# A change to a kernel

A Trainium2 kernel in raw Bass. Each change is traced through the code before it is run; then its result is given, and at the end why.

## The inputs

The reference program's inputs, by name, type and shape:

~~~text
x: float32 [4, 512, 128]
ctx_1024: float32 [4, 77, 128]
condB_tau: float32 [4]
fside_BxS2_0: float32 [4, 77]
condB_pt: float32 [4]
_lenS2: int32 [4]
L0_xcond_Wq: float32 [128, 128]
L0_xcond_bq: float32 [128]
L0_xcond_Wk: float32 [128, 128]
L0_xcond_bk: float32 [128]
L0_xcond_Wv: float32 [128, 128]
L0_xcond_bv: float32 [128]
L0_xcond_Wo: float32 [128, 128]
L0_xcond_bo: float32 [128]
L0_ffn_ln_gamma: float32 [128]
L0_ffn_ln_beta: float32 [128]
L0_ffn_Wr: float32 [8, 128]
L0_ffn_W12: float32 [8, 1024, 128]
L0_ffn_W3: float32 [8, 128, 512]
L1_xcond_Wq: float32 [128, 128]
L1_xcond_bq: float32 [128]
L1_xcond_Wk: float32 [128, 128]
L1_xcond_bk: float32 [128]
L1_xcond_Wv: float32 [128, 128]
L1_xcond_bv: float32 [128]
L1_xcond_Wo: float32 [128, 128]
L1_xcond_bo: float32 [128]
L1_ffn_w1: float32 [512, 128]
L1_ffn_conv_w: float32 [512, 1, 3]
L1_ffn_conv_b: float32 [512]
L1_ffn_w2: float32 [128, 512]
L2_xcond_W_a: float32 [128, 128]
L2_xcond_W_c: float32 [128, 256]
L2_ffn_Wqkv: float32 [6, 128, 3072]
L2_ffn_q_scale: float32 [6, 64]
L2_ffn_k_scale: float32 [6, 64]
L2_ffn_Wo: float32 [6, 1024, 128]
L2_ffn_ln_g: float32 [6, 128]
L2_ffn_ln_b: float32 [6, 128]
L2_ffn_W1: float32 [6, 128, 682]
L2_ffn_b1: float32 [6, 682]
L2_ffn_W2: float32 [6, 341, 128]
L2_ffn_b2: float32 [6, 128]
L3_xcond_Wq: float32 [128, 128]
L3_xcond_bq: float32 [128]
L3_xcond_Wk: float32 [128, 128]
L3_xcond_bk: float32 [128]
L3_xcond_Wv: float32 [128, 128]
L3_xcond_bv: float32 [128]
L3_xcond_Wo: float32 [128, 128]
L3_xcond_bo: float32 [128]
L3_ffn_Wg: float32 [8, 128]
L3_ffn_W1: float32 [8, 128, 512]
L3_ffn_b1: float32 [8, 512]
L3_ffn_W2: float32 [8, 512, 128]
L3_ffn_b2: float32 [8, 128]
~~~

## The kernel

This version passes the check below. Parts that the changes do not touch are left out, as marked.

~~~python
from contextlib import ExitStack
from itertools import chain
import numpy as np
import concourse.bass as bass
from concourse import mybir
F32 = mybir.dt.float32
# ... lines 7 to 12 stand in the diff
B, S, D, L = 4, 512, 128, 77
NT = B * S // 128
H = 16
# ... lines 16 to 28 left out
def view(ap, pat, **k):
    return ap.rearrange(pat, **k)
# ... lines 31 to 39 left out
        self.sem, self.n = sem, 0
# ... lines 41 to 46 left out
        self.K, self.base = K, {}
# ... lines 48 to 52 left out
    def at(self, event, n):
        return self.K.s[event], self.base[event] + n
class Memory:
# ... lines 56 to 58 left out
        self.ps = ctx.enter_context(nc.psum_tensor("ps", [128, 8, 512], F32))
        self.at = 0
    def words(self, n):
        a = self.at
        self.at += n
        assert self.at <= self.words_in_all, self.at
        return self.mem[:, a:a + n]
    def tile3(self, a, b):
        return view(self.words(a * b), "p (a b) -> p a b", a=a)
    def tile4(self, a, b, c):
        return view(self.words(a * b * c), "p (a b c) -> p a b c", a=a, b=b)
class Kernel:
    def __init__(self, nc, ctx, d, kept, slots, out):
# ... lines 72 to 74 left out
        self.ps = m.ps
        self.v, self.a, self.p = (Steps(self.s[n]) for n in ("vector_step", "scalar_step", "gpsimd_step"))
        words, tile3, tile4 = m.words, m.tile3, m.tile4
        self.X = tile3(NT, D)
        self.XN = tile3(NT, D)
        self.xT = tile3(B, 34 + S)
        self.ident = words(128)
# ... lines 82 to 88 left out
        self.identb = words(64).bitcast(BF16)
        self.maskb = view(words(512).bitcast(BF16), "p (m c) -> p m c", m=2)
        self.rotc = tile4(4, 2, 64)
        self.rots = tile4(4, 2, 64)
# ... lines 93 to 106 left out
        self.WgT = words(E)
        self.l2 = [dict(Wqkv=words(3072), Wo=tile3(8, 128), qs=tile3(2, 64)) for _ in range(2)]
# ... lines 109 to 115 stand in the diff
        self.xweights("1")
        self.xw["3"] = self.xw["0"]
# ... lines 118 to 126 left out
        words = self.m.words
# ... lines 128 to 134 left out
        sem = self.s["xw" + n]
# ... lines 136 to 139 left out
    def load_l2(self, e, i):
        w, sem, d = self.l2[i % 2], self.s[f"l2_{i % 2}"], self.d
        e.dma_start(w["Wqkv"], d["Wqkv"][i]).then_inc(sem, 16)
        e.dma_start(w["Wo"], d["L2Wo"][i]).then_inc(sem, 16)
# ... lines 144 to 147 left out
        w, sem, d = self.l2f, self.s["l2f"], self.d
# ... lines 149 to 174 left out
        for _ in range(3):
# ... lines 176 to 184 left out
    def norm_steps(self, e, src, dst, b, event, ready=None, before_write=None, twice=False):
# ... lines 186 to 200 left out
        for _ in self.root_steps(e, rs[:, c], self.va[:, c], self.rt[:, c], eps=(mv[:, c, 1], 1e-5), twice=twice):
# ... lines 202 to 206 left out
        for i in g:
            e.tensor_scalar(dst[:, i, :], src[:, i, :], mv[:, i, 0:1], rs[:, i:i + 1],
                            ALU.subtract, ALU.mult).then_inc(event, 1)
# ... lines 210 to 216 left out
        X = self.X
# ... lines 218 to 224 left out
    for sem, value in ends:
        e.wait_ge(sem, value)
class Prologue:
    def __init__(self, K):
        self.K = K
        self.delta = Delta(K, "delta", K.late)
        self.ends = [(K.s["first_cleared"], 4), (K.s["tau_scaled"], 1)]
    def sync(self, e):
        K, d, first = self.K, self.K.d, self.K.s["first"]
        e.dma_start(K.X, d["x"].rearrange("(t p) d -> p t d", p=128)).then_inc(first, 16)
        e.dma_start(K.ident, d["ident"]).then_inc(first, 16)
        e.dma_start(K.ctxT, d["ctxT"]).then_inc(first, 16)
        e.dma_start(K.hm4, d["hm4"]).then_inc(first, 16)
        e.dma_start(K.tauB, d["tau"].partition_broadcast(128)).then_inc(first, 16)
        e.dma_start(K.sel3, d["sel3"]).then_inc(first, 16)
        e.dma_start(K.deltaT[0:L], d["deltaT"]).then_inc(first, 16)
        e.dma_start(K.pick, d["pick"]).then_inc(first, 16)
# ... lines 242 to 249 left out
        e.dma_start(K.ptB, d["pt"].partition_broadcast(128)).then_inc(later, 16)
# ... lines 251 to 270 left out
        K = self.K
# ... lines 272 to 274 left out
        e.memset(K.zeros, 0.0).then_inc(K.s["first_cleared"], 1)
    def vector(self, e):
# ... lines 277 to 282 stand in the diff
        pass
    def tensor(self, e):
# ... lines 285 to 287 left out
        self.K, self.name = K, name
        m = K.m
        m.at = where
# ... lines 291 to 295 left out
        K, v = self.K, self.K.v
# ... lines 297 to 312 left out
            v(e.tensor_copy(K.dl3[:, :, h, :], dlt))
class CrossAttention:
# ... lines 315 to 322 stand in the diff
        self.w = K.xw[n]
        m = K.m
        m.at = where
        words, tile3, tile4 = m.words, m.tile3, m.tile4
        self.kTs = words(B * L)
        self.kz = tile4(B, 4, L)
        self.vz = tile3(B, 512)
        self.oz = tile3(4, 32)
# ... lines 331 to 340 stand in the diff
        assert pt_where or m.at <= K.late - 1024
        self.delta = Delta(K, "delta3", m.at) if early else None
        self.constants = (K.s["again"], 32) if early else (K.s["first"], 128)
        self.s = s = Events(K, self.TOTALS)
        self.ends = [s.at("added", self.NW)] + ([(K.s["constants"], 1)] if last else [])
    def tensor(self, e):
        K, s = self.K, self.s
        if not self.early:
            after(e, self.before)
            if self.beside:
                self.beside.pe_early(e)
# ... lines 352 to 354 left out
        self.pe_turn_rows(e, 0)
        self.pe_queries(e, 0)
# ... lines 357 to 381 stand in the diff
        e.matmul(ps[:, 7, 0:B * L], w["Wk"], view(K.ctxT, "p b l -> p (b l)"), start=True, stop=True,
                 skip_group_check=True).then_inc(s("keys_mm"), 1)
        for b in range(B):
            o = ps[0:L, 6, 128 * b:128 * b + 128]
            e.matmul(o, K.ctxT[:, b, :], w["Wv"], start=True, stop=False, skip_group_check=True)
            last = e.matmul(o, K.onesf[0:1, 0:L], w["bv"][0:1], start=False, stop=True, skip_group_check=True)
        last.then_inc(s("values_mm"), 1)
    def pe_turn_rows(self, e, b):
        K, s = self.K, self.s
# ... lines 391 to 396 stand in the diff
        e.wait_ge(*s.at("cols", b + 1))
        e.matmul(K.ps[:, 7, :], self.w["Wq"], K.chunk(b), start=True, stop=True,
                 skip_group_check=True).then_inc(s("queries_mm"), 1)
    def pe_score(self, e, w, k):
        K, s, b = self.K, self.s, w // 2
        t = 2 * (w % 2) + k // 2
        first = (0, 2, 4, 0)[k] if w == 0 else 0
        if k == 0 and w % 2 == 0:
            e.wait_ge(*s.at("queries", b + 1))
            e.wait_ge(*s.at("keys_spread", b + 1))
        if w:
            e.wait_ge(*s.at("maxed", 4 * w + k))
        elif k == 3:
            e.wait_ge(*s.at("maxed", 1))
        for x in range(2):
            j = 2 * (k % 2) + x
            p = slice(32 * j, 32 * j + 3)
            e.matmul(K.ps[:, first + x, 0:4 * L], K.ones3[p, 0:128], view(K.dl3[p, b], "p h l -> p (h l)"), start=True,
                     stop=False, skip_group_check=True)
        for x in range(2):
            j = 2 * (k % 2) + x
            p = slice(32 * j, 32 * j + 32)
            last = e.matmul(K.ps[:, first + x, 0:4 * L], self.qT[p, b % 2, 128 * t:128 * t + 128],
                            view(self.kz[p, b], "p h l -> p (h l)"), start=False, stop=True, skip_group_check=True)
# ... lines 421 to 433 stand in the diff
        b, cols = w // 2, slice(256 * (w % 2), 256 * (w % 2) + 256)
        if rd == 0:
            e.wait_ge(*s.at("max_cols", w + 1))
        for x in range(2):
            i = 2 * rd + x
            for j in range(4):
                p = slice(32 * j, 32 * j + 32)
                if x == 0 and q:
                    e.wait_ge(*s.at("exped", 4 * q - 3 + j))
                e.matmul(K.ps[0:L, 2 + j, 256 * x:256 * x + 256], self.kz[p, b, i, :], self.qT[p, b % 2, cols], start=True,
# ... lines 444 to 450 stand in the diff
    def pe_weigh(self, e, q):
        K, s, (w, rd) = self.K, self.s, divmod(q, 2)
        b, pt = w // 2, self.pt[q % 3]
        if q == 0:
# ... lines 455 to 461 stand in the diff
            for j in range(4):
                h = 32 * (4 * j + i)
                e.matmul(K.ps[32 * j:32 * j + 32, 6, 0:256], self.vz[0:L, b, h:h + 32], pt[0:L, j, x, :], start=i == 0,
                         stop=i == 3, skip_group_check=True)
            for j in range(4):
                last = e.matmul(K.ps[32 * j:32 * j + 32, 6, 256:512], self.oz[0:L, i, :], pt[0:L, j, x, :], start=False,
                                stop=i == 3, skip_group_check=True)
        last.then_inc(s("weighed"), 1)
# ... lines 470 to 481 stand in the diff
        last.then_inc(s("projected"), 1)
    def vector(self, e):
        K, s, v = self.K, self.s, self.K.v
        if not self.early:
            after(e, self.before)
            if self.beside:
                self.beside.v_early(e)
# ... lines 489 to 491 left out
        if not self.early:
            self.v_prepare(e, 0)
            self.fill(99)
            if not self.arrive:
                self.v_spread(e)
        self.v_prepare(e, 1)
        e.wait_ge(v.sem, self.framed)
# ... lines 499 to 533 stand in the diff
                return
    def v_start(self, e):
        K, s, v = self.K, self.s, self.K.v
        self.extra = iter(())
# ... lines 538 to 542 left out
        v(e.memset(self.oz[0:L], 0.0))
        e.wait_ge(v.sem, v.n)
        for i in range(4):
# ... lines 546 to 552 stand in the diff
        for b in range(B):
            e.tensor_tensor(self.kz[:, b], bc(self.kTs[:, b * L:b * L + L], 1, 4), bc(self.K.hm4, 2, L),
                            ALU.mult).then_inc(self.s("keys_spread"), 1)
    def v_prepare(self, e, b, ready=None, before_write=None):
        K = self.K
        if self.arrive:
            self.arrive(e, b)
            ready = K.v.sem, K.v.n
        self.extra = chain(self.extra, K.norm_steps(e, K.X, K.XN, b, self.s("rows"), ready, before_write))
# ... lines 562 to 584 stand in the diff
            after(e, self.before)
            self.a_start(e)
        e.wait_ge(*s.at("query_bias", 1))
        self.a_cols(e, 0)
        self.a_queries(e, 0)
# ... lines 590 to 609 stand in the diff
        e.wait_ge(*self.constants)
        e.activation(self.deltaB[0:L], K.deltaT[0:L], ACT.Copy, scale=SCALE8)
        e.wait_ge(*s.at("keys_mm", 1))
        e.activation(self.kTs, ps[:, 7, 0:B * L], ACT.Identity, bias=self.w["bk"]).then_inc(s("keys"), 1)
# ... lines 614 to 617 left out
        for i in range(4):
            e.activation(vz[0:L, :, :, i, 8 * i:8 * i + 8], pv[:, :, :, i, :], ACT.Copy).then_inc(s("values"), 1)
    def a_cols(self, e, b):
        K, s = self.K, self.s
        e.wait_ge(*s.at("rows_turned", b + 1))
        e.activation(K.chunk(b), K.ps[:, 7, :], ACT.Copy).then_inc(s("cols"), 1)
    def a_queries(self, e, b):
        K, s = self.K, self.s
        e.wait_ge(*s.at("queries_mm", b + 1))
        e.activation(self.qT[:, b % 2, :], K.ps[:, 7, :], ACT.Identity, bias=self.bqs[:, b:b + 1],
                     scale=K.tauB[:, b:b + 1]).then_inc(s("queries"), 1)
    def a_max(self, e, w):
        s = self.s
        e.wait_ge(*s.at("max_turn", w + 1))
        e.activation(self.mT[w % 2], self.K.ps[:, 7, 0:256], ACT.Copy).then_inc(s("max_cols"), 1)
    def gpsimd(self, e):
        K, s = self.K, self.s
# ... lines 635 to 640 left out
        for b in range(B):
            X = K.X[:, 4 * b:4 * b + 4, :]
            e.wait_ge(*s.at("rows", 4 * b + 4))
            e.tensor_tensor(X, X, bc(self.w["bo"], 1, 4), ALU.add).then_inc(s("row_bias"), 1)
# ... lines 645 to 649 left out
    K.m.at = K.base
    return K.m.tile3(E, 1024), K.m.tile4(E, 4, 128)
def moe3_weights(K):
    K.m.at = K.base
    return K.m.tile3(E, 512), K.m.tile4(E, 4, 128), K.m.tile3(E, 4), K.m.tile3(E, 128)
class Experts:
    TOTALS = dict(ready_rows=NT, rows_stored=16 * B, rows_turned=B, cols=B, routed=B, lessened=2, exped=2, one_hot=1, counted=1,
                  parts=1, col_hot=1, col_rows=1, col_tiles=1, low_hot=3, index=1, indexed=2,
# ... lines 658 to 660 left out
    def __init__(self, K, tag, cap, k_major, before):
        self.K, self.tag, self.cap, self.k_major, self.before = K, tag, cap, k_major, before
        self.folded = cap - 512 <= 32
        self.parts, self.ncols = (4, 4 * E + 2) if self.folded else (5, 5 * E)
        self.place_memory()
        words, tile3, tile4 = K.m.words, K.m.tile3, K.m.tile4
# ... lines 667 to 672 left out
        self.both = view(words(NT * E // 2).bitcast(BF16), "p (t e) -> p t e", t=NT)
# ... lines 674 to 702 left out
        K, s = self.K, self.s
# ... lines 704 to 710 left out
    def v_softmax(self, e, n, z):
# ... lines 712 to 717 left out
        e.tensor_tensor(probs, lg, bc(smax, 2, E), ALU.subtract).then_inc(s("lessened"), 1)
        e.wait_ge(*s.at("exped", n + 1))
# ... lines 720 to 735 left out
    def v_places(self, e):
        K, s, v, ps = self.K, self.s, self.K.v, self.K.ps
# ... lines 738 to 779 left out
        e.scalar_tensor_tensor(col, pos, 16384.0, low, ALU.add, ALU.subtract).then_inc(s("parts"), 1)
        self.v_rows_of_places(e)
        v(e.tensor_tensor(wt, fits, m8[:, :, 0:2].rearrange("p t k -> p k t"), ALU.mult))
    def v_rows_of_places(self, e):
        K, s, ps = self.K, self.s, self.K.ps
        low, col = view(self.low, "p k t -> p (k t)"), view(self.col, "p k t -> p (k t)")
        columns, slots = bc(K.columns[:, 0:self.ncols], 1, 2 * NT), lambda n: bc(K.idx, 1, n)
        e.wait_ge(*s.at("parts", 1))
# ... lines 788 to 798 left out
        K, s, ps = self.K, self.s, self.K.ps
# ... lines 800 to 838 left out
        K, s = self.K, self.s
# ... lines 840 to 843 left out
    def pe_count(self, e):
        K, s, n = self.K, self.s, NT * E
# ... lines 846 to 850 left out
        last = e.matmul(to, K.lowerb, hot, start=True, stop=False, skip_group_check=True)
        for t in range(1, NT):
            last = e.matmul(to[:, :, E * t:n], K.ones3, hot[:, :, 0:n - E * t], start=False, stop=t == NT - 1,
                            skip_group_check=True)
# ... lines 855 to 859 left out
    def pe_in(self, e, x):
        K, s, ps, m = self.K, self.s, self.K.ps, self.cap - 512
# ... lines 862 to 875 left out
        z, rows, _ = self.tail(x)
        e.transpose(ps[:, 7, 0:m], rows, K.ident[z, z]).then_inc(s("xe_turned"), 1)
    def pe_down(self, e, x):
# ... lines 879 to 884 left out
        for j in range(5):
# ... lines 886 to 888 left out
            for c in range(4):
                last = e.matmul(o, self.hT[r][:, c, 128 * j:128 * j + m], self.down[:, x, c, :], start=c == 0, stop=c == 3,
                                skip_group_check=True)
# ... lines 892 to 906 left out
        K, s = self.K, self.s
# ... lines 908 to 926 left out
    def p_rows_in(self, e, to, at, event):
        rows = self.fetch.bitcast(U32)[0:to.shape[0], at:at + 1]
# ... lines 929 to 942 left out
        K, s = self.K, self.s
# ... lines 944 to 958 left out
        K, v = self.K, self.K.v
# ... lines 960 to 966 left out
class SwigluExperts(Experts):
# ... lines 968 to 979 left out
        K, s = self.K, self.s
        yield from K.norm_steps(e, K.X, K.XN, b, s("ready_rows"), ready, twice=True)
    def a_columns(self, e, b):
        K, s = self.K, self.s
# ... lines 984 to 987 left out
    def pe_up(self, e, x, c):
        s, ps = self.s, self.K.ps
        for h, z in enumerate(self.halves):
# ... lines 991 to 994 left out
            cols = self.xTe[x % 2][:, z]
            e.matmul(ps[:, k, 0:n], self.W12[:, x, 128 * c:128 * c + 128], cols, start=True, stop=True,
                     skip_group_check=True)
            e.matmul(ps[:, k + 1, 0:n], self.W12[:, x, 512 + 128 * c:640 + 128 * c], cols, start=True, stop=True,
                     skip_group_check=True).then_inc(s("up"), 1)
    def v_experts(self, e):
        s, ps = self.s, self.K.ps
# ... lines 1002 to 1022 left out
        K, s, ps = self.K, self.s, self.K.ps
# ... lines 1024 to 1032 left out
        s, ps = self.s, self.K.ps
# ... lines 1034 to 1042 left out
        s, ps, r = self.s, self.K.ps, x % 3
# ... lines 1044 to 1048 left out
class GeluExperts(Experts):
# ... lines 1050 to 1057 left out
        K = self.K
        self.W1, self.down, self.b1, self.b2 = moe3_weights(K)
        K.m.at = max(K.m.at, K.base + 12288)
# ... lines 1061 to 1065 left out
        K, s = self.K, self.s
# ... lines 1067 to 1076 left out
    def a_experts(self, e):
        s = self.s
        e.wait_ge(*self.weights_loaded)
        for x in range(E):
            if x >= 2:
                e.wait_ge(*s.at("down", x - 1))
            for c in range(4):
                for h, z in enumerate(self.halves):
                    cell = 8 * x + 2 * c + h
                    e.wait_ge(*s.at("up", cell + 1))
                    e.activation(self.hT[x % 2][:, c, z], self.K.ps[:, cell % 6, 0:z.stop - z.start], ACT.Gelu,
                                 bias=self.b1[:, x, c:c + 1]).then_inc(s("hidden"), 1)
# ... lines 1089 to 1097 left out
        s, ps = self.s, self.K.ps
# ... lines 1099 to 1104 left out
    def v_out(self, e, x):
        s, ps, r = self.s, self.K.ps, x % 3
# ... lines 1107 to 1111 left out
        z, _, rows = self.tail(x)
        e.tensor_tensor(rows, ps[z, 7, 0:128], self.b2[z, x, :], ALU.add).then_inc(s("y"), 1)
class ConvMlp:
# ... lines 1115 to 1117 left out
    def __init__(self, K, before, ready, following=None):
        self.K, self.before, self.ready = K, before, ready
        m = K.m
        m.at = K.base + 6284
        words, tile3 = m.words, m.tile3
        self.tap_rows, self.taps = tile3(3, 512), tile3(3, 512)
        self.bias, self.rest, self.parts = words(512), words(512), words(512)
        self.part = view(words(768).bitcast(BF16), "p (j n) -> p j n", j=3)
# ... lines 1126 to 1131 left out
        m.at = K.base + 14544
# ... lines 1133 to 1139 left out
        K, s, v, ws, wm, wr, wt = self.K, self.s, self.K.v, self.ws, self.wm, self.wr, self.wt
# ... lines 1141 to 1160 left out
    def v_steps(self, e):
        K, s, v, three, rest, part = self.K, self.s, self.K.v, slice(0, 3), self.rest, self.part
# ... lines 1163 to 1183 left out
        K, s, v, XN = self.K, self.s, self.K.v, self.K.XN
# ... lines 1185 to 1212 left out
        K, s, window = self.K, self.s, self.window
        after(e, self.before)
        self.extra = iter(())
# ... lines 1216 to 1225 left out
                        self.extra = chain(self.extra, window.norm_steps(e, b, s.at("added", i + 1), s.at("rows_turned", b + 1)))
# ... lines 1227 to 1236 left out
    def fill(self, n):
        for _ in range(n):
            if next(self.extra, 1) == 1:
                return
# ... lines 1241 to 1291 left out
        K, s, b, j, k = self.K, self.s, i // 4, i % 4, i % 2
# ... lines 1293 to 1304 left out
        pt = self.K.ps[:, 2, 0:256].bitcast(BF16)
# ... lines 1306 to 1323 left out
        K, s, ps = self.K, self.s, self.K.ps
# ... lines 1325 to 1347 left out
        K, s = self.K, self.s
# ... lines 1349 to 1367 left out
        self.K, self.before = K, before
        m = K.m
        words, tile3 = m.words, m.tile3
        m.at = before.past
# ... lines 1372 to 1374 left out
        m.at = K.base
        self.zT = tile3(2, S)
        self.sb = [tile3(4, L) for _ in range(2)]
        self.mx = words(NT)
# ... lines 1379 to 1389 left out
        return self.K.norm_steps(e, self.K.X, self.K.XN, b, self.s("rows"), ready, before_write)
    def mask_steps(self, e):
        K, s, v = self.K, self.s, self.K.v
# ... lines 1393 to 1416 left out
        K, s, v = self.K, self.s, self.K.v
# ... lines 1418 to 1429 left out
        e.tensor_tensor(sb, sb, bc(self.mx[:, c], 2, L), ALU.subtract).then_inc(s("lessened"), 1)
# ... lines 1431 to 1443 left out
    def v_add(self, e, b):
        s, X = self.s, self.K.X[:, 4 * b:4 * b + 4, :]
        e.wait_ge(*s.at("gated", b + 1))
        e.tensor_tensor(X, X, view(self.th[b % 2], "p (a c) -> p a c", a=4), ALU.add).then_inc(s("gate_added"), 1)
    def tensor_part(self, e, b, n):
        K, s, ps = self.K, self.s, self.K.ps
# ... lines 1450 to 1493 left out
        e.activation(self.gs, self.gs, ACT.Exp, scale=-1.0 / 128).then_inc(s("bell"), 1)
    def scalar_part(self, e, b, n):
        K, s, ps = self.K, self.s, self.K.ps
# ... lines 1497 to 1522 left out
class LocalTransformer:
    NU = 8 * DEPTH
    NG = 2 * NU
    NF = 2 * DEPTH
# ... lines 1527 to 1548 left out
        self.K, self.before = K, before
        m = K.m
        m.at = K.base5
        words, tile3, tile4 = m.words, m.tile3, m.tile4
        queries = words(2 * 2048)
# ... lines 1554 to 1563 left out
        self.oT = tile4(8, 2, 128)
# ... lines 1565 to 1571 left out
        self.next = None
# ... lines 1573 to 1593 left out
        K, s = self.K, self.s
# ... lines 1595 to 1751 left out
        s, ps, k, j = self.s, self.K.ps, i // 2, i % 2
# ... lines 1753 to 1762 left out
        s, ps, u = self.s, self.K.ps, g // 2
# ... lines 1764 to 1796 left out
    def pe_weigh(self, e, g):
        s, ps, (u, half) = self.s, self.K.ps, divmod(g, 2)
        src = self.VN[u % 2] if half == 0 else self.VS
        e.wait_ge(*s.at("p_cols", g + 1))
        e.wait_ge(*s.at("p_cols_too", g + 1))
        if half == 0:
            e.wait_ge(*s.at("values", 4 * u + 4))
        else:
            e.wait_ge(*s.at("values_shifted", self.shifted(u)))
        banks = self.WEIGH
        after(e, self.freed[banks[0]])
        after(e, self.freed[banks[1]])
        for bb in range(2):
            for c in range(8):
                for wi in range(2):
                    for hp in range(2):
                        keys, at = slice(64 * wi, 64 * wi + 64), 256 * bb + 32 * c
                        last = e.matmul(ps[64 * hp:64 * hp + 64, banks[wi], at:at + 32],
                                        src[keys, bb, 128 * c + 64 * hp:128 * c + 64 * hp + 64],
                                        self.PT[keys, c % 2, c // 2, bb, hp ^ c % 2, :], start=True, stop=True, skip_group_check=True)
                    if bb == 1 and c == 7:
                        last.then_inc(s("weighed"), 1)
        self.freed[banks[0]] = [s.at("out_cols", 2 * g + 1)]
        self.freed[banks[1]] = [s.at("out_cols", 2 * g + 2)]
# ... lines 1821 to 1823 left out
    def pe_project(self, e, u):
        s, ps = self.s, self.K.ps
        hl, l, bp, t4 = self.place(u)
        e.wait_ge(*s.at("out_cols", 4 * u + 4))
        k = self.PROJECT
        after(e, self.freed[k])
        for bb in range(2):
            for c in range(8):
                last = e.matmul(ps[:, k, 128 * bb:128 * bb + 128], self.oT[:, c, bb, :], self.K.l2[l % 2]["Wo"][:, c, :],
                                start=c == 0, stop=c == 7, skip_group_check=True)
        last.then_inc(s("projected"), 1)
        self.freed[k] = [s.at("attention_added", u + 1)]
    def pe_shift(self, e, f):
        s, ps, X = self.s, self.K.ps, self.K.X
# ... lines 1838 to 1845 left out
        e.matmul(o[:, :, 1:4, :], self.K.carrym, xs[:, :, 0:3, :], start=False, stop=True,
                 skip_group_check=True).then_inc(s("shift_mm"), 1)
# ... lines 1848 to 1856 left out
    def pe_gates(self, e, f, bb):
        s = self.s
        e.wait_ge(*s.at("mlp_cols", 2 * f + bb + 1))
        for c, m in enumerate(self.CHUNKS):
# ... lines 1861 to 1863 left out
            e.matmul(self.K.ps[0:m, k, :], self.K.l2f["W1"][:, at:at + m], self.columns_up(f, bb), start=True, stop=True,
                     skip_group_check=True).then_inc(s("mlp_gated"), 1)
            self.freed[k] = [s.at("gelu", 6 * f + n + 1)]
    def pe_up(self, e, f, n):
        s, (bb, c), k = self.s, divmod(n, 3), self.UP[n]
        m, at = self.CHUNKS[c], 128 * c
        after(e, self.freed[k])
        e.matmul(self.K.ps[0:m, k, :], self.K.l2f["W1"][:, at:at + m], self.columns_up(f, bb), start=True, stop=True,
                 skip_group_check=True).then_inc(s("mlp_up"), 1)
# ... lines 1873 to 1887 left out
        K, s = self.K, self.s
        after(e, self.before)
        K.layernorm(e, K.X, K.X, s("x_normed"), before_write=s.at("kept", 16))
        self.extra = iter(())
# ... lines 1892 to 1960 left out
    def fill(self, n=1):
        for _ in range(n):
            if next(self.extra, 1) == 1:
                return
# ... lines 1965 to 1975 left out
        K, s, v, (u, bb) = self.K, self.s, self.K.v, divmod(r, 2)
# ... lines 1977 to 2020 left out
        for _ in self.refine_root(e, self.sr[z], self.ss[z], self.stmp[z]):
# ... lines 2022 to 2063 left out
        s, X = self.s, self.K.X
# ... lines 2065 to 2070 left out
        K, s, v, bp = self.K, self.s, self.K.v, f % 2
# ... lines 2072 to 2080 left out
        self.extra = chain(self.extra, self.v_mlp_root(e, f, c))
    def v_mlp_root(self, e, f, c):
        K = self.K
        e.wait_ge(*self.s.at("mlp_guessed", f + 1))
        for _ in self.refine_root(e, K.rs[:, c], K.va[:, c], K.rt[:, c]):
# ... lines 2086 to 2088 left out
        K, s, bp = self.K, self.s, f % 2
# ... lines 2090 to 2219 left out
        K, s, b, k = self.K, self.s, 2 * (hl % 2) + bb, self.TURN_X[bb]
# ... lines 2221 to 2259 left out
        K, s, a = self.K, self.s, self.K.a
# ... lines 2261 to 2265 left out
    def a_exp(self, e, g):
        p = view(self.PB[g % 2], "p o c w j -> p (o c w j)")
        e.wait_ge(*self.s.at("lessened", 2 * g + 2))
        e.activation(p, p, ACT.Exp).then_inc(self.s("exped"), 1)
    def a_turned_p(self, e, g):
        s, ps = self.s, self.K.ps
        if g >= 1:
            e.wait_ge(*s.at("weighed", 2 * g))
        e.wait_ge(*s.at("p_turned", 2 * g + 1))
        e.activation(view(self.PT[:, 0], "p c b h q -> p (c b h q)"), ps[:, self.TURN_P[0], :], ACT.Copy).then_inc(s("p_cols"), 1)
    def a_weighed(self, e, g):
        s, (u, half) = self.s, divmod(g, 2)
        if half == 0 and u >= 1:
            e.wait_ge(*s.at("projected", u))
        for wi in range(2):
            at = 64 * wi + 32 * (1 - half)
            e.wait_ge(*s.at("weighed", 2 * g + wi + 1))
            e.activation(view(self.oT, "p c b q -> p b c q")[:, :, :, at:at + 32],
                         view(self.K.ps[:, self.WEIGH[wi], :], "p (b c q) -> p b c q", b=2, c=8), ACT.Copy).then_inc(s("out_cols"), 1)
# ... lines 2285 to 2292 left out
        K, s, b = self.K, self.s, 2 * (f % 2) + bb
# ... lines 2294 to 2309 left out
    def gpsimd(self, e):
        K, s = self.K, self.s
# ... lines 2312 to 2364 left out
        e.wait_ge(*s.at("projected", self.NU))
        self.next.p_start(e)
    def p_rows(self, e, bp):
        s, half, X = self.s, slice(8 * bp, 8 * bp + 8), self.K.X
# ... lines 2369 to 2379 left out
        K, s, w = self.K, self.s, self.K.l2[l % 2]
# ... lines 2381 to 2389 left out
    def p_rotate(self, e, r, i):
        s, k, j = self.s, i // 2, i % 2
        t1, cols = self.T1[r % 2][k], slice(512 * j, 512 * j + 512)
        e.wait_ge(*s.at("rotated_half", 4 * r + i + 1))
        e.tensor_tensor(t1[:, cols], t1[:, cols], self.T2[:, cols], ALU.add).then_inc(s("rotated"), 1)
# ... lines 2395 to 2405 left out
    def p_pad(self, e, u):
        s, ur = self.s, u % 2
        if u >= 2:
            e.wait_ge(*s.at("scored", 4 * u - 4))
# ... lines 2410 to 2415 left out
        K, s, bp = self.K, self.s, f % 2
# ... lines 2417 to 2420 left out
    def sync(self, e):
        K, s = self.K, self.s
        rows = K.kept.rearrange("(t p) d -> p t d", p=128)
        after(e, self.before)
        e.dma_start(rows, K.X).then_inc(s("kept"), 16)
        for g in range(self.NG + 1):
# ... lines 2427 to 2429 left out
            if half == 0 and this:
                if u >= 1:
                    e.wait_ge(*s.at("weighed", 4 * u))
# ... lines 2433 to 2436 left out
            if half == 0 and last and (u - 1) % 8 == 7 and (u - 1) // 8 + 2 < DEPTH:
                l = (u - 1) // 8
                e.wait_ge(*s.at("projected", u))
# ... lines 2440 to 2446 left out
        e.dma_start(self.first_rows, rows).then_inc(s("back"), 16)
class Output:
# ... lines 2449 to 2456 left out
    def sync(self, e):
        K = self.K
        rows = K.out.rearrange("(t p) d -> p t d", p=128)
        for b in range(B):
            e.wait_ge(K.v.sem, self.batches[b])
            e.dma_start(rows[:, 4 * b:4 * b + 4, :], K.X[:, 4 * b:4 * b + 4, :]).then_inc(K.s["out"], 16)
# ... lines 2463 to 2466 left out
class LoadLast:
# ... lines 2468 to 2470 left out
    def sync(self, e):
# ... lines 2472 to 2476 left out
        e.dma_start(K.pick, K.d["pick"]).then_inc(K.s["again"], 16)
# ... lines 2478 to 2486 left out
def build(nc, d, kept, slots, out):
    ctx = ExitStack()
    with ctx:
# ... lines 2490 to 2496 stand in the diff
            for m in range(2):
                for w in range(2):
# ... lines 2499 to 2519 left out
        def _(e):
# ... lines 2521 to 2523 left out
        def _(e):
# ... lines 2525 to 2527 left out
        def _(e):
# ... lines 2529 to 2531 left out
        def _(e):
# ... lines 2533 to 2535 left out
        def _(e):
# ... lines 2537 to 2543 left out
def constants():
# ... lines 2545 to 2557 left out
    rows = lambda z: np.ascontiguousarray(z.reshape(4, 128, 2, dh).transpose(1, 0, 2, 3).astype(np.float32))
    p = np.arange(128)
    q, j = p[:, None] % 32, np.arange(64)[None, :]
    hidden = (j < q) | (j > q + 32)
    start = hidden | (j < 32)
    return dict(
        ident=np.eye(128, dtype=np.float32), lower=(p[:, None] < p[None, :]).astype(np.float32),
# ... lines 2565 to 2571 stand in the diff
    c = np.ascontiguousarray
    a = {"x": i["x"].reshape(B * S, D), "ctxT": c(i["ctx_1024"].transpose(2, 0, 1)),
         "ctxk": c(i["ctx_1024"].transpose(1, 0, 2)), "tau": i["condB_tau"], "pt": i["condB_pt"], "len": i["_lenS2"],
# ... lines 2575 to 2608 left out
def declare(nc, arrays):
    d = {k: nc.dram_tensor("in_" + k, v.shape, mybir.dt.from_np(v.dtype), kind="ExternalInput").ap()
         for k, v in arrays.items()}
    kept = nc.dram_tensor("kept", (B * S, D), F32, kind="Internal").ap()
# ... lines 2613 to 2624 left out
~~~

## The check

Each version is built for the chip and then run in the instruction-level simulator with its race detector on. The run must end, and the outputs must be finite and agree with the reference within bounds. A version can fail by a data race, a semaphore race, a deadlock, NaN or inf, wrong values, a read of memory that it has not written, or a refusal by the build. The simulator fills memory that was never written with NaN and refuses most reads of bytes that still belong to an earlier tile.

## Change 1, to the kernel above

~~~diff
--- before.py
+++ after.py
@@ -7,6 +7,7 @@
 BF16 = mybir.dt.bfloat16
 I32 = mybir.dt.int32
 U32 = mybir.dt.uint32
+U16 = mybir.dt.uint16
 ALU = mybir.AluOpType
 ACT = mybir.ActivationFunctionType
 AX = mybir.AxisListType
@@ -109,7 +110,8 @@
         self.l2f = dict(W1=words(682), W2=tile3(3, 128), b1=words(6), g=words(1), b=words(1))
         self.base5 = m.at
         self.ctxk = tile3(B, D)
-        self.pick = tile3(4, L)
+        self.pick = words(2 * (L + 1)).bitcast(U16)
+        self.pickb = view(self.pick.bitcast(BF16), "p (i l) -> p i l", i=4)[:, :, 0:L]
         self.deltaT = words(B)
         self.dl3 = view(words(2 * 4 * L).bitcast(BF16), "p (a b c) -> p a b c", a=B, b=4)
         self.xweights("0")
@@ -277,6 +279,7 @@
         K = self.K
         e.memset(K.ones3, 1.0)
         e.wait_ge(K.s["first"], 128)
+        K.v(e.tensor_copy(K.identb, K.ident))
         self.delta.vector(e)
         e.tensor_scalar(K.tauB, K.tauB, SCALE8, None, ALU.mult).then_inc(K.s["tau_scaled"], 1)
     def scalar(self, e):
@@ -315,8 +318,8 @@
     NW = NT // 2
     NQ = 2 * NW
     TOTALS = dict(keys_mm=1, values_mm=1, keys=1, values=4, query_bias=1, value_frame=2, keys_spread=B, rows=NT, row_bias=B,
-                  rows_turned=B, cols=B, queries_mm=B, queries=B, scored=4 * NW, maxed=4 * NW, max_turn=NW, max_cols=NW,
-                  lessened=4 * NQ, exped=4 * NQ, weighed=NQ, att=NW, projected=NW, added=NW)
+                  rows_turned=B, cols=B, queries_mm=B, queries=B, scored=4 * NW, maxed=4 * NW, max_parts=NW, max_turn=NW,
+                  max_cols=NW, lessened=4 * NQ, exped=4 * NQ, weighed=NQ, sums=NW, att=NW, projected=NW, added=NW)
     def __init__(self, K, n, where, before, arrive=None, last=None, early=False, pt_where=None):
         self.K, self.n, self.before, self.arrive, self.last, self.early = K, n, before, arrive, last, early
         self.norms = self.beside = None
@@ -331,10 +334,12 @@
         self.bqs = words(B)
         self.deltaB = words(B)
         self.qT = tile3(2, S)
-        self.mx = [tile3(2, 128) for _ in range(2)]
-        self.mT = [words(256) for _ in range(2)]
+        self.mx, self.rest = (tile4(2, 4, 4) for _ in range(2))
+        self.parts = [view(words(128).bitcast(BF16), "p (t c) -> p t c", t=2) for _ in range(2)]
+        self.mT = [words(128).bitcast(BF16) for _ in range(2)]
         self.rcp = words(256)
         self.oT = words(256)
+        self.sums = words(512)
         if pt_where:
             m.at = pt_where
         self.pt = [tile4(4, 2, 256) for _ in range(3)]
@@ -357,25 +362,35 @@
         for k in range(4):
             self.pe_score(e, 0, k)
         self.pe_turn_max(e, 0)
-        for q in range(self.NQ + 3):
-            w, rd = divmod(q, 2)
-            ahead, batch = w + 1 < self.NW, q % 4 == 1 and q // 4 + 1 < B
+        self.pe_score(e, 1, 0)
+        self.pe_score(e, 1, 1)
+        for w in range(self.NW + 1):
+            batch, next, next2 = w % 2 == 0 and w // 2 + 1 < B, w + 1 < self.NW, w + 2 < self.NW
+            if w < self.NW:
+                self.pe_less(e, 2 * w)
             if batch:
-                self.pe_turn_rows(e, q // 4 + 1)
-            if ahead:
-                self.pe_score(e, w + 1, 2 * rd)
+                self.pe_turn_rows(e, w // 2 + 1)
+            if next:
+                self.pe_score(e, w + 1, 2)
+            if w >= 1:
+                self.pe_weigh(e, 2 * w - 1)
             if batch:
-                self.pe_queries(e, q // 4 + 1)
-            if q < self.NQ:
-                self.pe_less(e, q)
-            if ahead:
-                self.pe_score(e, w + 1, 2 * rd + 1)
-            if rd == 1 and 1 <= w <= self.NW:
-                self.pe_project(e, w - 1)
-            if 1 <= q <= self.NQ:
-                self.pe_weigh(e, q - 1)
-            if rd == 1 and ahead:
+                self.pe_queries(e, w // 2 + 1)
+            if next:
+                self.pe_score(e, w + 1, 3)
+            if w < self.NW:
+                self.pe_less(e, 2 * w + 1)
+            if w >= 2:
+                self.pe_project(e, w - 2)
+            if next2:
+                self.pe_score(e, w + 2, 0)
+            if w < self.NW:
+                self.pe_weigh(e, 2 * w)
+            if next:
                 self.pe_turn_max(e, w + 1)
+            if next2:
+                self.pe_score(e, w + 2, 1)
+        self.pe_project(e, self.NW - 1)
     def pe_start(self, e):
         K, s, w, ps = self.K, self.s, self.w, self.K.ps
         e.wait_ge(K.s["xw" + self.n], 128)
@@ -391,6 +406,8 @@
         e.wait_ge(*s.at("rows", 4 * b + 4))
         if b:
             e.wait_ge(*s.at("max_cols", 2 * b - 1))
+        if b >= 2:
+            e.wait_ge(*s.at("added", 2 * b - 4))
         K.turn_rows(e, K.XN, b, 7).then_inc(s("rows_turned"), 1)
     def pe_queries(self, e, b):
         K, s = self.K, self.s
@@ -421,13 +438,16 @@
         last.then_inc(s("scored"), 1)
     def pe_turn_max(self, e, w):
         K, s = self.K, self.s
-        e.wait_ge(*s.at("maxed", 4 * w + 4))
-        if w >= 2:
-            e.wait_ge(*s.at("added", w - 1))
+        e.wait_ge(*s.at("max_parts", w + 1))
+        if w:
+            e.wait_ge(*s.at("max_cols", w))
+        if w >= 3:
+            e.wait_ge(*s.at("added", w - 2))
         else:
-            e.wait_ge(*s.at("queries", w + 1))
+            e.wait_ge(*s.at("queries", min(w // 2 + 1, B) if w < 2 else 2))
         for t in range(2):
-            last = e.transpose(K.ps[:, 7, 128 * t:128 * t + 128], self.mx[w % 2][:, t, :], K.ident)
+            last = e.matmul(K.ps[:, 7, 128 * t:128 * t + 128], self.parts[w % 2][:, t, :], K.identb, start=True, stop=True,
+                            skip_group_check=True)
         last.then_inc(s("max_turn"), 1)
     def pe_less(self, e, q):
         K, s, (w, rd) = self.K, self.s, divmod(q, 2)
@@ -444,7 +464,7 @@
                          stop=False, skip_group_check=True)
             for j in range(4):
                 p = slice(32 * j, 32 * j + 32)
-                last = e.matmul(K.ps[0:L, 2 + j, 256 * x:256 * x + 256], K.pick[p, i, :], self.mT[w % 2][p, :], start=False,
+                last = e.matmul(K.ps[0:L, 2 + j, 256 * x:256 * x + 256], K.pickb[p, i, :], self.mT[w % 2][p, :], start=False,
                                 stop=True, skip_group_check=True)
                 if x == 1:
                     last.then_inc(s("lessened"), 1)
@@ -455,7 +475,7 @@
             e.wait_ge(*s.at("values", 4))
             e.wait_ge(*s.at("value_frame", 2))
         if rd == 0 and w:
-            e.wait_ge(*s.at("att", w))
+            e.wait_ge(*s.at("sums", w))
         e.wait_ge(*s.at("exped", 4 * q + 4))
         for x in range(2):
             i = 2 * rd + x
@@ -470,12 +490,11 @@
     def pe_project(self, e, w):
         K, s = self.K, self.s
         e.wait_ge(*s.at("att", w + 1))
-        if w % 2 == 1 and (w + 1) // 2 + 1 < B:
-            e.wait_ge(*s.at("queries", (w + 1) // 2 + 2))
-        elif w + 1 < self.NW:
-            e.wait_ge(*s.at("max_cols", w + 2))
-        else:
+        if w:
             e.wait_ge(*s.at("added", w))
+        if w + 2 < self.NW:
+            e.wait_ge(*s.at("max_cols", w + 3))
+            e.wait_ge(*s.at("queries", (w + 2) // 2 + 1 + (w % 2 == 0 and (w + 2) // 2 + 1 < B)))
         for t in range(2):
             last = e.matmul(K.ps[:, 7, 128 * t:128 * t + 128], self.oT[:, 128 * t:128 * t + 128], self.w["Wo"], start=True,
                             stop=True, skip_group_check=True)
@@ -499,35 +518,47 @@
         for k in range(4):
             self.v_max(e, 0, k)
             self.fill(4)
+        self.v_parts(e, 0)
+        for k in range(2):
+            self.v_max(e, 1, k)
+            self.fill(4)
         self.fill(99)
-        for q in range(self.NQ + 3):
-            w, rd = divmod(q, 2)
-            if rd == 0 and w % 2 == 1 and w // 2 + 2 < B:
+        for w in range(self.NW + 1):
+            next, next2 = w + 1 < self.NW, w + 2 < self.NW
+            if w % 2 == 0 and w // 2 + 2 < B:
                 self.v_prepare(e, w // 2 + 2)
-            if self.last and q == self.NQ - 2:
+            if self.last and w == self.NW - 1:
                 self.last(e)
-            for k in (2 * rd, 2 * rd + 1):
-                if w + 1 < self.NW:
-                    self.v_max(e, w + 1, k)
-                    self.fill(6 if self.norms else 3)
-            if rd == 1 and 1 <= w <= self.NW:
-                e.wait_ge(*s.at("projected", w))
-                X = K.X[:, 2 * (w - 1):2 * w, :]
-                if w % 2 == 1:
-                    e.wait_ge(*s.at("row_bias", w // 2 + 1))
-                e.tensor_tensor(X, X, view(K.ps[:, 7, 0:256], "p (a c) -> p a c", a=2), ALU.add).then_inc(s("added"), 1)
-                if self.norms and w % 2 == 0:
-                    self.extra = chain(self.extra, self.norms(e, w // 2 - 1, s.at("added", w)))
-                    if w + 2 == self.NW:
-                        self.fill(999)
-            if rd == 0 and 1 <= w <= self.NW:
+            if next:
+                self.v_max(e, w + 1, 2)
+                self.fill(3)
+                self.v_max(e, w + 1, 3)
+                self.v_parts(e, w + 1)
+            if w >= 2:
+                self.v_add(e, w - 2)
+            if next2:
+                self.v_max(e, w + 2, 0)
+                self.fill(1)
+            if w >= 1:
                 self.v_divide(e, w - 1)
+            if next2:
+                self.v_max(e, w + 2, 1)
                 self.fill(3)
-            if q % 4 == 0:
+            if w % 2 == 1:
                 self.fill(99)
-            if q == 0 and self.beside:
+            if w == 0 and self.beside:
                 self.extra = chain(self.extra, self.beside.v_steps(e))
+        self.v_add(e, self.NW - 1)
         self.fill(999)
+    def v_add(self, e, w):
+        K, s = self.K, self.s
+        e.wait_ge(*s.at("projected", w + 1))
+        if w % 2 == 0:
+            e.wait_ge(*s.at("row_bias", w // 2 + 1))
+        X = K.X[:, 2 * w:2 * w + 2, :]
+        e.tensor_tensor(X, X, view(K.ps[:, 7, 0:256], "p (a c) -> p a c", a=2), ALU.add).then_inc(s("added"), 1)
+        if self.norms and w % 2 == 1:
+            self.extra = chain(self.extra, self.norms(e, w // 2, s.at("added", w + 1)))
     def fill(self, n):
         for _ in range(n):
             if next(self.extra, 1) == 1:
@@ -546,7 +577,7 @@
             last = e.memset(self.oz[0:L, i, 8 * i:8 * i + 8], 1.0)
         last.then_inc(s("value_frame"), 1)
         for r in range(2):
-            v(e.memset(self.mx[r], 0.0))
+            v(e.memset(self.parts[r], 0.0))
         self.framed = v.n
     def v_spread(self, e):
         e.wait_ge(*self.s.at("keys", 1))
@@ -562,23 +593,32 @@
     def v_max(self, e, w, k):
         s = self.s
         first = (0, 2, 4, 0)[k] if w == 0 else 0
-        o = view(self.mx[w % 2][:, k // 2, :], "p (j c) -> p j c", j=4)[:, 2 * (k % 2):2 * (k % 2) + 2, 0:4]
         e.wait_ge(*s.at("scored", 4 * w + k + 1))
-        if w >= 2 and k == 0:
+        e.tensor_reduce(self.mx[:, k // 2, 2 * (k % 2):2 * (k % 2) + 2, :],
+                        view(self.K.ps[:, first:first + 2, 0:4 * L], "p a (h l) -> p a h l", h=4), AX.X,
+                        ALU.max).then_inc(s("maxed"), 1)
+    def v_parts(self, e, w):
+        s, v, rest = self.s, self.K.v, self.rest
+        part = view(self.parts[w % 2], "p t (j c) -> p t j c", j=4)
+        e.wait_ge(*s.at("maxed", 4 * w + 4))
+        if w >= 2:
             e.wait_ge(*s.at("max_turn", w - 1))
-        e.tensor_reduce(o, view(self.K.ps[:, first:first + 2, 0:4 * L], "p a (h l) -> p a h l", h=4), AX.X,
-                        ALU.max).then_inc(s("maxed"), 1)
+        t = v(e.tensor_copy(part[:, :, :, 0:4], self.mx))
+        e.wait_ge(v.sem, t)
+        t = v(e.tensor_tensor(rest, self.mx, part[:, :, :, 0:4], ALU.subtract))
+        e.wait_ge(v.sem, t)
+        t = v(e.tensor_copy(part[:, :, :, 4:8], rest))
+        e.wait_ge(v.sem, t)
+        e.tensor_tensor(part[:, :, :, 8:12], rest, part[:, :, :, 4:8], ALU.subtract).then_inc(s("max_parts"), 1)
     def v_divide(self, e, w):
-        s, v, ps = self.s, self.K.v, self.K.ps
-        e.wait_ge(*s.at("weighed", 2 * w + 2))
-        if w:
-            e.wait_ge(*s.at("att", w))
-        t = v(e.reciprocal(self.rcp, ps[:, 6, 256:512]))
+        s, v = self.s, self.K.v
+        e.wait_ge(*s.at("sums", w + 1))
+        t = v(e.reciprocal(self.rcp, self.sums[:, 256:512]))
         self.fill(1)
         e.wait_ge(v.sem, t)
         if w:
             e.wait_ge(*s.at("projected", w))
-        e.tensor_tensor(self.oT, ps[:, 6, 0:256], self.rcp, ALU.mult).then_inc(s("att"), 1)
+        e.tensor_tensor(self.oT, self.sums[:, 0:256], self.rcp, ALU.mult).then_inc(s("att"), 1)
     def scalar(self, e):
         K, s, ps = self.K, self.s, self.K.ps
         if not self.early:
@@ -590,20 +630,38 @@
         if self.early:
             after(e, self.before)
         self.a_max(e, 0)
-        for q in range(self.NQ):
-            w, rd = divmod(q, 2)
-            ahead, batch = w + 1 < self.NW, q % 4 == 1 and q // 4 + 1 < B
+        for w in range(self.NW):
+            batch = w % 2 == 0 and w // 2 + 1 < B
+            self.a_exp(e, 2 * w, 0)
+            self.a_exp(e, 2 * w, 1)
             if batch:
-                self.a_cols(e, q // 4 + 1)
-                self.a_queries(e, q // 4 + 1)
-            for j in range(4):
-                if q >= 3 and j == 0:
-                    e.wait_ge(*s.at("weighed", q - 2))
-                e.wait_ge(*s.at("lessened", 4 * q + j + 1))
-                e.activation(view(self.pt[q % 3][0:L, j], "p a c -> p (a c)"), ps[0:L, 2 + j, :], ACT.Exp,
-                             bias=self.deltaB[0:L, w // 2:w // 2 + 1]).then_inc(s("exped"), 1)
-            if rd == 1 and ahead:
+                self.a_cols(e, w // 2 + 1)
+            self.a_exp(e, 2 * w, 2)
+            self.a_exp(e, 2 * w, 3)
+            if batch:
+                self.a_queries(e, w // 2 + 1)
+            if w:
+                self.a_sums(e, w - 1)
+            self.a_exp(e, 2 * w + 1, 0)
+            self.a_exp(e, 2 * w + 1, 1)
+            self.a_exp(e, 2 * w + 1, 2)
+            self.a_exp(e, 2 * w + 1, 3)
+            if w + 1 < self.NW:
                 self.a_max(e, w + 1)
+        self.a_sums(e, self.NW - 1)
+    def a_exp(self, e, q, j):
+        s, w = self.s, q // 2
+        if q >= 3 and j == 0:
+            e.wait_ge(*s.at("weighed", q - 2))
+        e.wait_ge(*s.at("lessened", 4 * q + j + 1))
+        e.activation(view(self.pt[q % 3][0:L, j], "p a c -> p (a c)"), self.K.ps[0:L, 2 + j, :], ACT.Exp,
+                     bias=self.deltaB[0:L, w // 2:w // 2 + 1]).then_inc(s("exped"), 1)
+    def a_sums(self, e, w):
+        s = self.s
+        if w:
+            e.wait_ge(*s.at("att", w))
+        e.wait_ge(*s.at("weighed", 2 * w + 2))
+        e.activation(self.sums, self.K.ps[:, 6, :], ACT.Copy).then_inc(s("sums"), 1)
     def a_start(self, e):
         K, s, ps = self.K, self.s, self.K.ps
         e.wait_ge(K.s["xw" + self.n], 128)
@@ -2490,7 +2548,6 @@
         K = Kernel(nc, ctx, d, kept, slots, out)
         def later_constants(e):
             v = K.v
-            v(e.tensor_copy(K.identb, K.ident))
             e.wait_ge(K.s["later"], 192)
             v(e.tensor_copy(K.lowerb, K.lower))
             v(e.tensor_scalar(K.columns, K.idx[:, 0:5 * E], 128.0, None, ALU.mult))
@@ -2565,7 +2622,8 @@
         shiftm=(p[:, None] == p[None, :] - 1).astype(np.float32),
         carrym=((p[:, None] == 127) & (p[None, :] == 0)).astype(np.float32),
         hm4=(p[:, None] % 32 // 8 == np.arange(4)[None, :]).astype(np.float32),
-        pick=np.repeat(-(p[:, None] % 32 == np.arange(4)[None, :]).astype(np.float32)[:, :, None], L, 2), rotc=rows(c), rots=rows(s),
+        pick=np.repeat(((p[:, None] % 32 < 12) & (p[:, None] % 4 == np.arange(4)[None, :])).astype(np.uint16) * np.uint16(0xBF80),
+                       L + 1, 1), rotc=rows(c), rots=rows(s),
         masks=np.stack([hidden, start], 1).astype(np.float32) * np.float32(NEG),
         idx=np.arange(128, dtype=np.float32), row=(127 - p)[:, None].astype(np.float32), sel3=(p[:, None] % 32 == np.arange(3)[None, :]).astype(np.float32))
 def layout(i):
~~~

### Trace

1. Hunks, in order.
- `U16` is added. `K.pick` becomes 156 words seen as 312 uint16, with `pickb` a bf16 view `[128, 4, 77]`.
- `Prologue.vector` gains the `identb` copy, and `later_constants` loses it.
- `TOTALS` gains `max_parts` and `sums`.
- Tiles: one fp32 `mx`, a `rest`, two bf16 `parts`, bf16 `mT`, and a 512-word `sums`.
- The PE loop is rewritten over `w`. The waits of `pe_turn_rows`, `pe_turn_max`, `pe_weigh` and `pe_project` change (banks 6 and 7).
- Vector gets `v_parts` and `v_add`, and `v_divide` reads `sums`. Scalar gets `a_exp` and `a_sums`.
- `constants()` builds `pick` as uint16.

2. Is `pick` consistent? 2*(77+1) = 156 words = 312 uint16, and the view has i=4, l=78, cut to 77. The host array is (128,4) repeated 78 times, giving (128,312), each i-block contiguous. 0xBF80 is bf16 -1.0. It stands where p%32 < 12 and p%4 == i. `v_parts` puts heads at columns 0:4, 4:8 and 8:12 of each 32-column block, so row 32j+4m+h carries part m of head h. The matmul subtracts the sum of three parts. Shapes 32x77 and 32x256, both bf16, agree. Columns 12:32 come from `v(e.memset(self.parts[r], 0.0))`, awaited at `framed`, so no NaN enters.

3. Is the replacement for the transpose legal? `parts[w % 2][:, t, :]` and `identb` are both bf16 128x128, written fp32 to bank 7 with `start=True`. TensorE writes fp32 to PSUM; ScalarE then copies fp32 PSUM to bf16 SBUF. The values are already bf16, so the copy is exact. `identb` has one writer, in the prologue, after `first` reaches 128, which covers the `ident` DMA. PE reads it after `max_parts` 1, and vector has by then waited on its cumulative `v.sem`, which counts the copy. That closes the first read.

4. Vector hazards in `v_parts`. It waits `maxed` 4w+4 before reading `mx`, and a `v.sem` wait separates each dependent pair. The single `mx` is overwritten by `v_max(w+1, 0)`, issued after `v_parts(w)`, whose last reader of `mx` was awaited. `parts[w%2]` for w=2 waits `max_turn` 1, the turn of w=0. `rest` is rewritten only after later `maxed` increments from the same engine. No gap here.

5. Bank 7, the order issued by PE: rows0, queries0, max0, rows1, queries1, max1, max2, rows2, queries2, project0, max3, project1, max4, rows3, queries3, project2, max5, project3, max6, project4, max7, project5, 6, 7. Each needs its predecessor's reader done.
- max0: `queries` 1.
- rows1: `max_cols` 1.
- max1: the formula gives min(0+1, 4) = 1, yet queries1 is read under `queries` 2. Is that a conflict between PE and ScalarE? `exped` 4 does not cover it, since `a_queries(1)` is issued after `a_exp(0,3)`. But PE issues `pe_score(e, 2, 0)` before `pe_turn_max(e, 1)`, and there `k == 0 and w % 2 == 0` waits `queries` b+1 = 2. Covered by that line.
- max2: `max_cols` 2. rows2: `max_cols` 3.
- project0: `queries` 2+1 = 3 and `max_cols` 3.
- max3: `added` 1. project1: `max_cols` 4. max4: `added` 2. rows3: `max_cols` 5.
- project2: `queries` 3+1 = 4.
- max5, max6, max7: `added` 3, 4, 5. project3, 4, 5: `max_cols` 6, 7, 8.
- project6 and 7: `added` 6 and 7.
Every pair is ordered.

6. Bank 6. `pe_weigh(2w)` waits `sums` w, so the copy of w-1 has ended. `a_sums(w)` waits `weighed` 2w+2, and `att` w before overwriting `sums`. `v_divide` waits `sums` w+1; `oT` is guarded by `projected` w. `rcp` of w is rewritten only after `att` w, through `sums`.

7. Deadlock, first trips. At w=0 PE runs less0, rows1 (rows 8, done by vector's `fill(99)` before its loop, which needs only scores (1,0) and (1,1), issued before PE's loop), score(1,2), queries1, score(1,3), less1, score(2,0), weigh0, max1, score(2,1). Scalar runs exp(0,0:2), cols1, exp(0,2:4), queries1, exp(1,*), max1. No wait points forward. At w=1, weigh2 waits `sums` 1, needing weigh1, issued earlier, and exp(2,*), fed by less2. rows2 waits 12 rows, finished by `fill(99)` closing vector's w=1, which needs score(3,1), already issued.

8. Middle and last trips. w=2: vector's `v_add(0)` needs project0, which needs `att` 1 from w=1; max3 then waits `added` 1. Vector's divide1 needs `sums` 2 from weigh3. At w=8 PE runs weigh15 and project6 (`att` 7 from vector w=7); vector runs `v_add(6)` and divide7, then `v_add(7)` after project7. All sixteen weighs and eight projects occur. `a_sums(7)` comes after scalar's loop and serves divide7. The circle never closes.

9. Buffers across batches. `qT[b%2]` for b=2 is overwritten after `queries_mm` 3, issued behind less3, the last user of batch 0. `mT[w%2]` is overwritten after max turn w, behind the lesses of w-2. `pt[q%3]` waits `weighed` q-2.

10. Space. From `where`: 3716+8+1024 = 4748 words, then old 512+512+512 = 6284, new 64+256+256+256+256+512 = 6348. `ConvMlp` places `m.at = K.base + 6284`, unchanged. If the neighbouring attention lies at `K.base`, the last 64 words of `sums` fall on the head of `tap_rows`. Are both alive? The lines placing the attention, and `ConvMlp`'s users of `tap_rows`, are left out. The first write of that end of `sums` is `a_sums(0)`, after `weighed` 2. `beside.pe_early(e)` and `beside.v_early(e)` are issued at the very start of PE and vector, ahead of it through `weighed` and `max_parts`. If only those read `tap_rows`, it is dead by then. A later reader in `beside.v_steps` would make it a race or wrong taps. The visible head of `v_steps` names `rest` and `part`, not `tap_rows`. This stays open without a shown fault.

11. The assertion `m.at <= K.late - 1024` sees 64 words more, while `pick` gives back 152 words to what follows it. `K.late` is not shown.

12. Weighing. Arithmetic, bank order and progress all close. The riskiest printed access is max1 in bank 7, closed by the `queries` wait in `pe_score(2, 0)`; the residual risk is the 64-word overlap with `tap_rows`, whose deciding lines are unseen. The forecast is a pass, with a race as the likelier alternative.

Verdict before the run: it passes the check (chance of passing: 64 in 100).

### Result

The version passed the check.

## Why change 1 passed

A near version failed with a data race:

~~~text
PsumBankConflict: PSUM bank conflict (core 0): Activation READ(ps) and the earlier PE WRITE(ps) both use PSUM bank 7, partitions 0-31, and nothing orders them: the earlier instruction is PE instruction #219 and engine Activation is only synchronized with PE instructions through #213.
Prior Instruction I-16677 :  PE Matmult out=[dt.float32@ps_set+3968:[[4096, 128], [1, 128]]] in=[dt.float32@mem_set+20534:[[53100, 128], [1, 128]], dt.float32@mem_set+41232:[[53100, 128], [1, 128]]] start_tensor_calc=True stop_tensor_calc=True tile_size=(128, 128) tile_position=(0, 0)  update:S[s_projected]++1
[cut]
~~~

From that version to this one (the hunks that bear on the fault; 4 others are left out):

~~~diff
--- before.py
+++ after.py
@@ -373,6 +373,4 @@
             if next:
                 self.pe_score(e, w + 1, 2)
-            if w >= 2:
-                self.pe_project(e, w - 2)
             if w >= 1:
                 self.pe_weigh(e, 2 * w - 1)
@@ -383,11 +381,14 @@
             if w < self.NW:
                 self.pe_less(e, 2 * w + 1)
-                if next2:
-                    self.pe_score(e, w + 2, 0)
-                if next:
-                    self.pe_turn_max(e, w + 1)
+            if w >= 2:
+                self.pe_project(e, w - 2)
+            if next2:
+                self.pe_score(e, w + 2, 0)
+            if w < self.NW:
                 self.pe_weigh(e, 2 * w)
-                if next2:
-                    self.pe_score(e, w + 2, 1)
+            if next:
+                self.pe_turn_max(e, w + 1)
+            if next2:
+                self.pe_score(e, w + 2, 1)
         self.pe_project(e, self.NW - 1)
     def pe_start(self, e):
@@ -487,9 +491,11 @@
         K, s = self.K, self.s
         e.wait_ge(*s.at("att", w + 1))
-        e.wait_ge(*s.at("queries", min(w // 2 + 2, B)))
         if w:
             e.wait_ge(*s.at("added", w))
+        if w + 2 < self.NW:
+            e.wait_ge(*s.at("max_cols", w + 3))
+            e.wait_ge(*s.at("queries", (w + 2) // 2 + 1 + (w % 2 == 0 and (w + 2) // 2 + 1 < B)))
         for t in range(2):
-            last = e.matmul(K.ps[:, 7, 256 + 128 * t:384 + 128 * t], self.oT[:, 128 * t:128 * t + 128], self.w["Wo"], start=True,
+            last = e.matmul(K.ps[:, 7, 128 * t:128 * t + 128], self.oT[:, 128 * t:128 * t + 128], self.w["Wo"], start=True,
                             stop=True, skip_group_check=True)
         last.then_inc(s("projected"), 1)
~~~

The tight place is PSUM bank 7, which row turns, queries, turned maxima and projections share between PE, Activation and Vector. The PSUM page's rule decides it: two engines must not touch one bank and quadrant at once, and issue order on PE says nothing about Activation's reads.

In the near version, loop trip w=2 issued `pe_turn_rows(e, 2)`, `pe_score(e, 3, 2)`, then `pe_project(e, 0)`, whose only waits were `att` 1 and `queries` min(0//2+2, 4) = 2. `a_cols(e, 2)` waits only `rows_turned`, so it could read while the projection wrote. The message names the write: 3968 = 7*512+384, updating `s_projected`. The read is likely `a_cols`: if the row turn's last instruction is #213, four score matmuls and two projection matmuls end at #219. Columns 256:512 did not help: the conflict goes by bank and quadrant, not by column, and the turned rows fill the whole bank besides.

In the passing version the projection comes after `pe_queries`, which waits `cols` 3, and it waits `max_cols` 3 and `queries` (0+2)//2+1+1 = 3 itself. `a_queries(e, 2)` runs after `a_cols(e, 2)` on Activation, so both reads have ended. At w=4, `project(2)` waits `queries` 4 for the same reason.

On a chip. No chip run of this version is shown, and a pass in the simulator leaves that open.

The trace in hindsight. Step 5 decided it: it listed the bank 7 users in PE order from rows0 on (the keys matmul of `pe_start` also writes the bank and is not in the list), including rows2, queries2, project0, and closed project0 with `queries` 3 and `max_cols` 3. The near version issued project0 ahead of queries2 and waited only `queries` 2, so nothing ordered it after batch 2's reads by Activation. Step 12 put the greatest risk at max1 instead; that pair does close at `pe_score(e, 2, 0)`, which waits `queries` 2.

The recounts hold: 3716+8+1024 = 4748, 6284 before and 6348 after, 308-156 = 152.

Step 10 rested on left-out lines for the 64-word overlap with `tap_rows`, and step 11 on the unseen `K.late`. The pass shows that the checker found no fault in either; it does not show which unseen line protects them.

To carry over. When a PE loop that shares one PSUM bank is reordered, list the bank's users in the new issue order and, for each write, find the wait that covers the previous reader on the other engine, on trips with an optional extra user too.
